# A change to a kernel

A Trainium2 kernel in raw Bass. Each change is traced through the code before it is run; then its result is given, and at the end why.

## The inputs

From the reference program:

~~~python
kernel_name = 'mk_adj_resnorm_d1_adj_r2_fb7ef5'
~~~

The reference program's inputs, by name, type and shape:

~~~text
x: float32 [128, 128, 384]
adj: float32 [128, 128, 128]
L0_gnn_Wl: float32 [2, 384, 384]
L0_gnn_bl: float32 [2, 384]
L0_gnn_Ws: float32 [2, 384, 384]
L0_gnn_bs: float32 [2, 384]
L0_gnn_Wr: float32 [2, 384, 384]
L0_gnn_br: float32 [2, 384]
L0_gnn_ln_w: float32 [2, 384]
L0_gnn_ln_b: float32 [2, 384]
~~~

## The kernel

This version passes the check below. Parts that the changes do not touch are left out, as marked.

~~~python
from contextlib import ExitStack
import concourse.bass as bass
from concourse import mybir
F32 = mybir.dt.float32
F32R = mybir.dt.float32r
ALU = mybir.AluOpType
ACT = mybir.ActivationFunctionType
AX = mybir.AxisListType
P = 128
B = 32
UP, LOW, SELF = range(3)
HI, LO = range(2)
TERMS = [(HI, HI), (LO, HI), (HI, LO)]
NEGMAX, EXPSUM, ADJSUM, DENOM, DIAG, COLS = range(6)
ATTN_EPS = 1e-10
GNN_EPS = 1e-12
OUT_EPS = 1e-5
MOST = 3.4e38
def graph_block(nc: bass.Bass, xT: bass.AP, x: bass.AP, adj: bass.AP, WT: bass.AP, bias: bass.AP,
# ... lines 20 to 30 stand in the diff
        def bank(name, shape):
            return ctx.enter_context(nc.psum_tensor(name, shape, F32))
        def sem(name):
            return ctx.enter_context(nc.semaphore(name))
        w_raw = sb("w_raw", [P, 2, 3, C, D])
        w = sb("w", [P, 2, 3, 2, C, D], F32R)
        bias_all = sb("bias_all", [P, 2, 3, D])
        gain1 = sb("gain1", [P, C])
        shift1 = sb("shift1", [P, C])
        gain2 = sb("gain2", [P, D])
        shift2 = sb("shift2", [P, D])
        ident = sb("ident", [P, P])
        ident_r = sb("ident_r", [P, P], F32R)
        sides = sb("sides", [P, 2, P])
        neg_half = sb("neg_half", [P, 1])
        xt_raw = sb("xt_raw", [P, 2, C, N])
        xn = sb("xn", [P, 2, D])
        adj_tile = [sb("adj_layer1", [P, 2, N]), sb("adj_layer2", [P, 2, N])]
        hT = [sb("hT_layer1", [P, 2, 2, C, N], F32R), sb("hT_layer2", [P, 2, 2, C, N], F32R)]
        cross = [sb(f"cross{k}", [P, N], F32R) for k in (1, 2)]
        U = [sb(f"scores{k}", [P, N]) for k in (1, 2)]
        A = [sb(f"attn{k}", [P, N]) for k in (1, 2)]
# ... lines 53 to 60 stand in the diff
        proj_split = [sb(f"proj_split{k}", [P, 2, 2, D], F32R) for k in (1, 2)]
        gathered = sb("gathered", [P, D])
        normed = sb("normed", [P, D])
        stats6 = sb("stats6", [P, 3, 6])
        rows = [sb(f"rows{k}", [P, 2, COLS]) for k in (1, 2)]
        y = sb("y", [P, D])
        moments = sb("moments", [P, 3, 2])
        neg_mean = sb("neg_mean", [P, 3])
        eps_units = [sb(f"eps_units{k}", [P, 2]) for k in (1, 2)]
        veps = sb("veps", [P, 3])
        rstd = sb("rstd", [P, 3])
        nbias = sb("nbias", [P, 3])
        o = sb("o", [P, 2, D])
        p_proj = bank("p_proj", [P, 3, 512])
        p_gather = [bank("p_gather1", [P, 512]), bank("p_gather2", [P, 512])]
        p_score = [bank("p_score1", [P, 4, N]), bank("p_score2", [P, 4, N])]
        E = [p_score[0][:, 2, :], p_score[1][:, 2, :]]
# ... lines 78 to 85 stand in the diff
        s_w = [[sem(f"s_w{k}_{name}") for name in ("up", "low", "self")] for k in (1, 2)]
        s_bias = [sem("s_bias1"), sem("s_bias2")]
        s_const = sem("s_const")
        s_xt = [sem("s_xt_even"), sem("s_xt_odd")]
# ... lines 90 to 97 stand in the diff
        s_ident_r = sem("s_ident_r")
        s_ident_p = sem("s_ident_p")
        s_w_hi = [[sem(f"s_w_hi{k}_{name}") for name in ("up", "low", "self")] for k in (1, 2)]
        s_w_lo = [sem("s_w_lo1"), sem("s_w_lo2")]
        def per_layer(name):
            return [sem(f"{name}1"), sem(f"{name}2")]
        s_hi = per_layer("s_hi")
        s_lo = per_layer("s_lo")
        s_parts = per_layer("s_parts")
        s_score = per_layer("s_score")
        s_cross = per_layer("s_cross")
        s_negmax = per_layer("s_negmax")
# ... lines 110 to 116 stand in the diff
        s_side = per_layer("s_side")
        s_side_hi = per_layer("s_side_hi")
        s_side_lo = per_layer("s_side_lo")
        s_proj = per_layer("s_proj")
        s_self = per_layer("s_self")
        s_biased = per_layer("s_biased")
        s_self_biased = per_layer("s_self_biased")
        s_proj_hi = per_layer("s_proj_hi")
        s_proj_lo = per_layer("s_proj_lo")
        s_gather = per_layer("s_gather")
        s_whole = per_layer("s_whole")
        s_stats = per_layer("s_stats")
        s_moments = per_layer("s_moments")
        s_veps = per_layer("s_veps")
        s_rstd = per_layer("s_rstd")
        s_nbias = sem("s_nbias")
        s_normed = sem("s_normed")
        s_rows_blocks = sem("s_rows_blocks")
        s_normedT = sem("s_normedT")
        s_relu = sem("s_relu")
        s_scaled = sem("s_scaled")
        s_shifted = sem("s_shifted")
        s_y = sem("s_y")
        s_y_stats = sem("s_y_stats")
        s_y_moments = sem("s_y_moments")
        s_y_rstd = sem("s_y_rstd")
        s_y_nbias = sem("s_y_nbias")
        s_y_veps = sem("s_y_veps")
        s_o = sem("s_o")
        def live(i, b):
            return not isinstance(i, int) or 0 <= b < G
        def done(eng, s, b):
            if not isinstance(b, int) or b >= 0:
                eng.wait_ge(s, b + 1)
# ... lines 151 to 167 stand in the diff
            eng.wait_ge(s, count)
        def low_projections(op, eng, k, b):
            done(eng, s_proj_hi[k], b)
# ... lines 171 to 177 stand in the diff
            for i in range(FIRST):
                iteration(i, i % 2)
            with eng.Fori(FIRST, LAST - UNROLL + 1, UNROLL) as i:
                for n in range(UNROLL):
                    iteration(i + n, n % 2)
            for i in range(LAST, END):
                iteration(i, i % 2)
        def col(tile, slot, k):
            return tile[:, slot, k:k + 1]
        block = ctx.enter_context(nc.Block())
        @block.sync
        def _(sp):
            for b in (0, 1, 2):
                if b == 2:
                    done(sp, s_lo[0], 0)
                sp.dma_start(xt_raw[:, b % 2], xT[b]).then_inc(s_xt[b % 2], 16)
                if b == 0:
                    for which in range(3):
                        sp.dma_start(w_raw[:, 0, which], WT[0, :, which]).then_inc(s_w[0][which], 16)
                if b < 2:
                    sp.dma_start(adj_tile[0][:, b], adj[b]).then_inc(s_adj[0][b], 16)
                if b == 1:
                    sp.dma_start(bias_all[:, 0], bias[0].partition_broadcast(P)).then_inc(s_bias[0], 16)
                    for which in range(3):
                        sp.dma_start(w_raw[:, 1, which], WT[1, :, which]).then_inc(s_w[1][which], 16)
                    sp.dma_start(bias_all[:, 1], bias[1].partition_broadcast(P)).then_inc(s_bias[1], 16)
                    sp.dma_start(gain1[:], gain_cols).then_inc(s_const, 16)
# ... lines 205 to 259 stand in the diff
        @block.tensor
        def _(pe):
            def score_step(k, slot, n):
                return nc.tensor.matmul(p_score[k][:, HI:LO + 1, :], hT[k][:, slot, HI, n, :],
                                        hT[k][:, slot, HI:LO + 1, n, :], start=(n == 0), stop=(n == C - 1))
            def project_step(k, slot, which, n):
                c, (mv, st) = n // 3, TERMS[n % 3]
                return nc.tensor.matmul(p_proj[:, which, 0:D], hT[k][:, slot, st, c, :],
                                        w[:, k, which, mv, c, :], start=(n == 0), stop=(n == 8))
            def project_and_score(i, k, b, slot, other, b_other, slot_other, b_before, first, last_part,
# ... lines 270 to 274 left out
                for n in range(18):
                    if project:
                        if isinstance(b, int) and b == 0 and n % 3 == 0:
                            pe.wait_ge(s_w_lo[k], n // 3 + 1)
                        last = project_step(k, slot, UP + n // 9, n % 9)
                    if score and n == first:
                        done(pe, s_lo[other], b_other)
                        done(pe, s_diag[other], b_other - 1)
                    if score and n >= first and (n - first) % 2 == 0 and (n - first) // 2 < C:
                        step = score_step(other, slot_other, (n - first) // 2)
                        if (n - first) // 2 == C - 1:
                            step.then_inc(s_parts[other], 1)
                    if b_gather is not None and n == 16:
                        gather(k, b_gather)
                    if score and n == last_part:
                        done(pe, s_cross[other], b_other)
                        nc.tensor.matmul(p_score[other][:, HI, :], cross[other][:], ident_r[:], start=False,
# ... lines 292 to 299 stand in the diff
                        pe.wait_ge(s_w_lo[k], 3 * C)
                    for n in range(9):
                        last = project_step(k, slot, SELF, n)
                    last.then_inc(s_self[k], 1)
            def gather(k, b):
                done(pe, s_side_lo[k], b)
                done(pe, s_proj_lo[k], b)
                done(pe, s_whole[0] if k == 0 else s_y, b - 1)
                for side in (UP, LOW):
                    for n, (mv, st) in enumerate(TERMS):
                        last = nc.tensor.matmul(p_gather[k][:, 0:D], AT_split[k][:, st, side, :],
                                                proj_split[k][:, mv, side, :],
                                                start=(side == UP and n == 0), stop=(side == LOW and n == 2))
                last.then_inc(s_gather[k], 1)
# ... lines 314 to 334 stand in the diff
        @block.vector
        def _(dve):
            def row_moments(k, b, slot):
                done(dve, s_gather[k], b)
                done(dve, s_diag[k], b)
                nc.vector.scalar_tensor_tensor(
                    out=ctx_rows[k], in0=proj[k][:, SELF, :], scalar=col(rows[k], slot, DIAG),
                    in1=p_gather[k][:, 0:D], op0=ALU.mult, op1=ALU.add).then_inc(s_whole[k], 1)
                done(dve, s_whole[k], b)
                nc.vector.bn_stats(stats6[:, k], ctx_rows[k]).then_inc(s_stats[k], 1)
                done_apart(dve, s_stats[k], b)
                nc.vector.bn_aggr(moments[:, k], stats6[:, k]).then_inc(s_moments[k], 1)
            def row_variance(k, b, slot):
                done(dve, s_moments[k], b)
                done(dve, s_denom2[k], b)
                return nc.vector.tensor_scalar(veps[:, k:k + 1], eps_units[k][:, slot:slot + 1], GNN_EPS,
                                               moments[:, k, 1:2], ALU.mult, ALU.add)
            def normalise_layer1(i, q):
                row_moments(0, i - 1, q)
                row_variance(0, i - 1, q)
# ... lines 355 to 361 stand in the diff
                                               op1=ALU.mult).then_inc(s_scaled, 1)
            def output_rows(i, p):
                b = i - 4
                done(dve, s_rstd[1], b)
                done(dve, s_scaled, b)
                nc.vector.scalar_tensor_tensor(out=ctx_rows[1], in0=ctx_rows[1], scalar=rstd[:, 1:2],
                                               in1=shift2[:], op0=ALU.mult, op1=ALU.add).then_inc(s_shifted, 1)
                done(dve, s_shifted, b)
                moved(dve, s_xn, b, p)
                done(dve, s_o, b - 1)
                nc.vector.scalar_tensor_tensor(out=y[:], in0=ctx_rows[1], scalar=0.0,
                                               in1=xn[:, p, :], op0=ALU.max,
                                               op1=ALU.add).then_inc(s_y, 1)
                done(dve, s_y, b)
                nc.vector.bn_stats(stats6[:, 2], y[:]).then_inc(s_y_stats, 1)
                done_apart(dve, s_y_stats, b)
                nc.vector.bn_aggr(moments[:, 2], stats6[:, 2]).then_inc(s_y_moments, 1)
                done(dve, s_y_moments, b)
                nc.vector.tensor_scalar(veps[:, 2:3], moments[:, 2, 1:2], OUT_EPS, None, ALU.add)
                nc.vector.tensor_scalar(neg_mean[:, 2:3], moments[:, 2, 0:1], -1.0, None,
                                        ALU.mult).then_inc(s_y_veps, 1)
            def low_rows(b, slot):
                done(dve, s_hi[1], b)
                nc.vector.tensor_tensor(hT[1][:, slot, LO], relu_T, hT[1][:, slot, HI].bitcast(F32),
                                        ALU.subtract).then_inc(s_lo[1], 1)
            def add_bias(k, b, sides_too):
                if isinstance(b, int) and b == 0:
                    dve.wait_ge(s_bias[k], 16)
                if sides_too:
                    done(dve, s_proj[k], b)
                    nc.vector.tensor_tensor(proj[k][:, UP:LOW + 1, :], p_proj[:, UP:LOW + 1, 0:D],
                                            bias_all[:, k, UP:LOW + 1, :], ALU.add).then_inc(s_biased[k], 1)
                else:
                    done(dve, s_self[k], b)
                    nc.vector.tensor_tensor(proj[k][:, SELF, :], p_proj[:, SELF, 0:D],
                                            bias_all[:, k, SELF, :], ALU.add).then_inc(s_self_biased[k], 1)
            def scaled_scores(k, b, slot):
# ... lines 399 to 419 stand in the diff
                dve.wait_ge(s_w_hi[k][which], 1)
                nc.vector.tensor_tensor(w[:, k, which, LO], w_raw[:, k, which],
                                        w[:, k, which, HI].bitcast(F32), ALU.subtract).then_inc(s_w_lo[k], C)
# ... lines 423 to 428 left out
            for c in range(C):
# ... lines 430 to 432 left out
                                        w[:, 0, UP, HI, c].bitcast(F32), ALU.subtract).then_inc(s_w_lo[0], 1)
            low_weights(0, LOW)
# ... lines 435 to 489 stand in the diff
        @block.scalar
        def _(act):
            def cross_scores(k, b):
                done(act, s_parts[k], b)
                nc.scalar.activation(cross[k][:], p_score[k][:, LO, :], ACT.Copy).then_inc(s_cross[k], 1)
            def exponentials(k, b, slot):
                done(act, s_negmax[k], b)
                nc.scalar.activation(E[k], U[k][:], ACT.Exp, bias=col(rows[k], slot, NEGMAX),
                                     scale=-1.0, accum_out=col(rows[k], slot, EXPSUM)).then_inc(s_exp[k], 1)
            def high_sides(k, b):
                done(act, s_side[k], b)
                done(act, s_gather[k], b - 1)
                nc.scalar.activation(AT_split[k][:, HI], AT[k][:], ACT.Copy).then_inc(s_side_hi[k], 1)
            def high_projections(k, b):
                done(act, s_biased[k], b)
                nc.scalar.activation(proj_split[k][:, HI], proj[k][:, UP:LOW + 1, :],
                                     ACT.Copy).then_inc(s_proj_hi[k], 1)
            def normalise(which, rows_in, rows_out, s_rows):
# ... lines 508 to 521 stand in the diff
                                                bias=shift1[:, c:c + 1], scale=gain1[:, c:c + 1])
                last.then_inc(s_relu, 1)
# ... lines 524 to 533 stand in the diff
                nc.scalar.activation(hT[0][:, slot, HI], xt_raw[:, slot], ACT.Copy).then_inc(s_hi[0], 1)
            def high_weights(k, which):
# ... lines 536 to 538 left out
            high_input(0, 0)
            cross_scores(0, 0)
# ... lines 541 to 579 stand in the diff
                if isinstance(i, int) and i == 1:
                    high_weights(1, SELF)
# ... lines 582 to 590 stand in the diff
                nc.gpsimd.tensor_tensor(AT_split[k][:, LO], AT[k][:], AT_split[k][:, HI].bitcast(F32),
                                        ALU.subtract).then_inc(s_side_lo[k], 1)
# ... lines 593 to 595 left out
            def negative_bias(which):
                return nc.gpsimd.tensor_tensor(nbias[:, which:which + 1], neg_mean[:, which:which + 1],
                                               rstd[:, which:which + 1], ALU.mult)
            def deviation_layer1(b):
                done(pool, s_veps[0], b)
# ... lines 601 to 603 left out
            def deviation_layer2(b):
                done(pool, s_veps[1], b)
                reciprocal_root(1).then_inc(s_rstd[1], 1)
            def deviation_output(b):
                done(pool, s_y_veps, b)
# ... lines 609 to 621 stand in the diff
                                        ALU.subtract).then_inc(s_lo[0], 1)
            nc.gpsimd.memset(ident[:], 0.0).then_inc(s_setup, 1)
            nc.gpsimd.memset(sides[:], 1.0).then_inc(s_setup, 1)
# ... lines 625 to 628 left out
            nc.gpsimd.affine_select(out=sides[:, UP, :], in_=sides[:, UP, :], compare_op=ALU.is_gt, fill=0.0,
                                    base=0, pattern=[[-1, P]], channel_multiplier=1).then_inc(s_setup, 1)
            nc.gpsimd.affine_select(out=sides[:, LOW, :], in_=sides[:, LOW, :], compare_op=ALU.is_gt,
                                    fill=0.0, base=0, pattern=[[1, P]],
# ... lines 633 to 674 stand in the diff
    import concourse.bacc as bacc
    from concourse.bass_utils import run_bass_kernel_spmd
    G, N, D = x.shape
    C = D // P
    W = np.stack([L0_gnn_Wl, L0_gnn_Wr, L0_gnn_Ws], axis=1)
    W = W.reshape(2, 3, D, C, P).transpose(0, 4, 1, 3, 2)
    arrays = {
        "xT": np.asarray(x).reshape(G, N, C, P).transpose(0, 3, 2, 1),
        "x": x,
        "adj": adj,
        "WT": W,
        "bias": np.stack([L0_gnn_bl, L0_gnn_br, L0_gnn_bs], axis=1),
        "gain_cols": np.asarray(L0_gnn_ln_w)[0].reshape(C, P).T,
        "shift_cols": np.asarray(L0_gnn_ln_b)[0].reshape(C, P).T,
# ... lines 689 to 699 left out
~~~

## The check

Each version is built for the chip and then run in the instruction-level simulator with its race detector on. The run must end, and the outputs must be finite and agree with the reference within bounds. A version can fail by a data race, a semaphore race, a deadlock, NaN or inf, wrong values, a read of memory that it has not written, or a refusal by the build. The simulator fills memory that was never written with NaN and refuses most reads of bytes that still belong to an earlier tile.

## Change 1, to the kernel above

~~~diff
--- before.py
+++ after.py
@@ -20,11 +20,11 @@
                 gain_cols: bass.AP, shift_cols: bass.AP, gain_row: bass.AP, shift_row: bass.AP, out: bass.AP):
     G, N, D = x.shape
     C = D // P
-    assert N == P and D == C * P and G % 4 == 0 and G >= 12
+    assert N == P and D == C * P and G % 4 == 0 and G >= 16
     SCALE = float(D) ** -0.5
-    FIRST, LAST = 4, G - 4
+    FIRST, LAST = 8, G - 4
     UNROLL = 4
-    END = G + 4
+    END = G + 5
     with ExitStack() as ctx:
         def sb(name, shape, dtype=F32):
             return ctx.enter_context(nc.sbuf_tensor(name, shape, dtype))
@@ -53,8 +53,8 @@
         diag_scratch = [sb(f"diag_scratch{k}", [P, N]) for k in (1, 2)]
         AT = [sb(f"attnT{k}", [P, 2, N]) for k in (1, 2)]
         AT_split = [sb(f"attnT_split{k}", [P, 2, 2, N], F32R) for k in (1, 2)]
-        A_blocks = [sb(f"attn_blocks{k}", [P, N]) for k in (1, 2)]
-        AT_whole = [sb(f"attnT_whole{k}", [P, N]) for k in (1, 2)]
+        A_blocks = sb("attn_blocks", [P, 2, 2, N])
+        AT_whole = sb("attnT_whole", [P, 2, N])
         rows_blocks = sb("rows_blocks", [P, D])
         rowsT = sb("rowsT", [P, C, N])
         proj = [sb(f"proj{k}", [P, 3, D]) for k in (1, 2)]
@@ -78,8 +78,7 @@
         p_rows = bank("p_rows", [P, 4, N])
         p_attnT = p_rows[:, 3, :]
         ident_p = [p_score[0][:, 3, :], p_score[1][:, 3, :]]
-        attn_mem = [[nc.dram_tensor(f"attn_mem{k}_{slot}", (P, N), F32, kind="Internal").ap()
-                     for slot in range(2)] for k in (1, 2)]
+        attn_mem = [nc.dram_tensor(f"attn_mem_{slot}", (P, 2, N), F32, kind="Internal").ap() for slot in range(2)]
         rows_mem = [nc.dram_tensor(f"rows_mem_{slot}", (P, D), F32, kind="Internal").ap() for slot in range(2)]
         ctx_rows = [gathered[:], p_gather[1][:, 0:D]]
         relu_T = p_rows[:, 0:C, :]
@@ -90,8 +89,8 @@
         s_xn = [sem("s_xn_even"), sem("s_xn_odd")]
         s_adj = [[sem("s_adj1_even"), sem("s_adj1_odd")], [sem("s_adj2_even"), sem("s_adj2_odd")]]
         s_out = [sem("s_out_even"), sem("s_out_odd")]
-        s_attn_out = [[sem(f"s_attn_out{k}_{name}") for name in ("even", "odd")] for k in (1, 2)]
-        s_attn_in = [[sem(f"s_attn_in{k}_{name}") for name in ("even", "odd")] for k in (1, 2)]
+        s_attn_out = [sem("s_attn_out_even"), sem("s_attn_out_odd")]
+        s_attn_in = [sem("s_attn_in_even"), sem("s_attn_in_odd")]
         s_rows_out = [sem("s_rows_out_even"), sem("s_rows_out_odd")]
         s_rows_in = [sem("s_rows_in_even"), sem("s_rows_in_odd")]
         s_setup = sem("s_setup")
@@ -110,7 +109,6 @@
         s_exp = per_layer("s_exp")
         s_attn = per_layer("s_attn")
         s_diag = per_layer("s_diag")
-        s_denom = per_layer("s_denom")
         s_denom2 = per_layer("s_denom2")
         s_attn_blocks = per_layer("s_attn_blocks")
         s_attnT = sem("s_attnT")
@@ -151,17 +149,16 @@
         def moved(eng, pair, b, slot):
             if not isinstance(b, int) or b >= 0:
                 eng.wait_ge(pair[slot], (b - slot) * 8 + 16)
-        def moved_and_done(eng, pair, b, slot, s):
-            count, moves = b, (b - slot) * 8 + 16
-            if not isinstance(b, int):
-                count, moves = eng.snap(count), eng.snap(moves)
-            if not isinstance(b, int) or b >= 1:
-                eng.wait_ge(s, count)
-            eng.wait_ge(pair[slot], moves)
-        def gathered_in(eng, pair, b, slot):
-            eng.wait_ge(pair[slot], (b - slot) * 32 + 64)
-        def direct(i, b):
+        def attn_moves(i, slot):
+            return (i - slot) * 8 + 16
+        def direct(i, k, b):
+            return isinstance(i, int) and (b == 0 if k == 0 else G - 2 <= b < G)
+        def direct_rows(i, b):
             return isinstance(i, int) and b == G - 1
+        def attn_layers(i):
+            first = 0 if live(i, i + 1) and not direct(i, 0, i + 1) else 1
+            last = 2 if live(i, i - 3) and not direct(i, 1, i - 3) else 1
+            return first, last
         def done_apart(eng, s, b):
             count = b + 1 if isinstance(b, int) else eng.snap(b + 1)
             eng.wait_ge(s_setup, 5)
@@ -171,7 +168,7 @@
             op.tensor_tensor(proj_split[k][:, LO], proj[k][:, UP:LOW + 1, :],
                              proj_split[k][:, HI].bitcast(F32), ALU.subtract).then_inc(s_proj_lo[k], 1)
         def last_graph(i):
-            return isinstance(i, int) and i == G + 1
+            return isinstance(i, int) and i == G + 2
         def by_vector(i, k, b):
             return isinstance(i, int) and (0 <= b < 2 if k == 0 else G - 2 <= b < G)
         def run(eng, iteration):
@@ -205,55 +202,73 @@
                     sp.dma_start(shift1[:], shift_cols).then_inc(s_const, 16)
                     sp.dma_start(gain2[:], gain_row.partition_broadcast(P)).then_inc(s_const, 16)
                     sp.dma_start(shift2[:], shift_row.partition_broadcast(P)).then_inc(s_const, 16)
-            def store_attn(k, b, slot):
-                done(sp, s_attn_blocks[k], b)
-                sp.dma_start(attn_mem[k][slot], A_blocks[k][:]).then_inc(s_attn_out[k][slot], 16)
-            def load_attn(k, b, slot):
-                moved_and_done(sp, s_attn_out[k], b, slot, s_side[k])
-                blocks = attn_mem[k][slot].rearrange("(r a) (s b) -> s a r b", a=B, b=B)
+            def store_attn(i, slot):
+                first, last = attn_layers(i)
+                blocks1, blocks2 = i + 1, i - 2
+                if not isinstance(i, int):
+                    blocks1, blocks2 = sp.snap(blocks1), sp.snap(blocks2)
+                if first == 0:
+                    sp.wait_ge(s_attn_blocks[0], blocks1)
+                if last == 2:
+                    sp.wait_ge(s_attn_blocks[1], blocks2)
+                if first < last:
+                    sp.dma_start(attn_mem[slot][:, first:last], A_blocks[:, slot, first:last]).then_inc(
+                        s_attn_out[slot], 16)
+            def load_attn(i, slot):
+                first, last = attn_layers(i)
+                if first == last:
+                    return
+                moves, cut1, cut2 = attn_moves(i, slot), i + 1, i - 3
+                if not isinstance(i, int):
+                    moves, cut1, cut2 = sp.snap(moves), sp.snap(cut1), sp.snap(cut2)
+                sp.wait_ge(s_attn_out[slot], moves)
+                if first == 0:
+                    sp.wait_ge(s_side[0], cut1)
+                if last == 2 and (not isinstance(i, int) or i >= 4):
+                    sp.wait_ge(s_side[1], cut2)
+                blocks = attn_mem[slot].rearrange("(r a) k (s b) -> s a k r b", a=B, b=B)
                 for s in range(4):
-                    sp.dma_start(AT_whole[k][s * B:(s + 1) * B, :].rearrange("a (r b) -> a r b", b=B),
-                                 blocks[s]).then_inc(s_attn_in[k][slot], 16)
+                    sp.dma_start(AT_whole[s * B:(s + 1) * B, first:last, :].rearrange("a k (r b) -> a k r b", b=B),
+                                 blocks[s][:, first:last]).then_inc(s_attn_in[slot], 16)
             def store_rows(b, slot):
                 done(sp, s_rows_blocks, b)
                 sp.dma_start(rows_mem[slot], rows_blocks[:]).then_inc(s_rows_out[slot], 16)
             def load_rows(b, slot):
-                moved_and_done(sp, s_rows_out, b, slot, s_relu)
+                moves, read = (b - slot) * 8 + 16, b
+                if not isinstance(b, int):
+                    moves, read = sp.snap(moves), sp.snap(read)
+                sp.wait_ge(s_rows_out[slot], moves)
+                if not isinstance(b, int) or b >= 1:
+                    sp.wait_ge(s_relu, read)
                 blocks = rows_mem[slot].rearrange("(r a) (c s b) -> s a c r b", a=B, b=B, c=C)
                 for s in range(4):
                     sp.dma_start(rowsT[s * B:(s + 1) * B, :, :].rearrange("a c (r b) -> a c r b", b=B),
                                  blocks[s]).then_inc(s_rows_in[slot], 16)
-            store_attn(0, 0, 0)
+            done(sp, s_diag[0], 0)
             sp.dma_start(adj_tile[0][:, 0], adj[2]).then_inc(s_adj[0][0], 16)
             def iteration(i, p):
                 q = 1 - p
-                if live(i, i):
-                    load_attn(0, i, p)
                 if live(i, i + 3):
                     done(sp, s_lo[0], i + 1)
                     sp.dma_start(xt_raw[:, q], xT[i + 3]).then_inc(s_xt[q], 16)
-                if live(i, i - 1) and not direct(i, i - 1):
+                if live(i, i - 1):
+                    done(sp, s_attn[1], i - 3)
+                    sp.dma_start(adj_tile[1][:, q], adj[i - 1]).then_inc(s_adj[1][q], 16)
+                if live(i, i - 1) and not direct_rows(i, i - 1):
                     store_rows(i - 1, q)
-                if live(i, i - 2) and not direct(i, i - 2):
-                    store_attn(1, i - 2, p)
-                if live(i, i - 1) and not direct(i, i - 1):
+                store_attn(i, p)
+                if live(i, i - 3):
+                    done(sp, s_y, i - 5)
+                    sp.dma_start(xn[:, q], x[i - 3]).then_inc(s_xn[q], 16)
+                if live(i, i - 1) and not direct_rows(i, i - 1):
                     load_rows(i - 1, q)
-                if live(i, i):
-                    done(sp, s_attn[1], i - 2)
-                    sp.dma_start(adj_tile[1][:, p], adj[i]).then_inc(s_adj[1][p], 16)
-                if live(i, i - 2):
-                    done(sp, s_y, i - 4)
-                    sp.dma_start(xn[:, p], x[i - 2]).then_inc(s_xn[p], 16)
-                if live(i, i - 2) and not direct(i, i - 2):
-                    load_attn(1, i - 2, p)
+                load_attn(i, p)
                 if live(i, i + 3):
                     done(sp, s_attn[0], i + 1)
                     sp.dma_start(adj_tile[0][:, q], adj[i + 3]).then_inc(s_adj[0][q], 16)
-                if live(i, i + 1):
-                    store_attn(0, i + 1, q)
-                if live(i, i - 4):
-                    done(sp, s_o, i - 4)
-                    sp.dma_start(out[i - 4], o[:, p]).then_inc(s_out[p], 16)
+                if live(i, i - 5):
+                    done(sp, s_o, i - 5)
+                    sp.dma_start(out[i - 5], o[:, q]).then_inc(s_out[q], 16)
             run(sp, iteration)
             moved(sp, s_out, G - 2, 0)
             moved(sp, s_out, G - 1, 1)
@@ -292,8 +307,10 @@
                                          stop=True, skip_group_check=True).then_inc(s_score[other], 1)
                 if project:
                     last.then_inc(s_proj[k], 1)
-                    if k == 1 and direct(i, b):
+                    if direct(i, k, b):
                         done(pe, s_attn[k], b)
+                        if k == 1:
+                            done(pe, s_lo[1], G - 1)
                         nc.tensor.transpose(p_attnT, A[k][:], ident[:]).then_inc(s_attnT, 1)
                     done(pe, s_self_biased[before], b_last)
                     if isinstance(b, int) and b == 0:
@@ -314,21 +331,24 @@
             pe.wait_ge(s_setup, 5)
             pe.wait_ge(s_ident_r, 1)
             pe.wait_ge(s_ident_p, 2)
-            project_and_score(-1, 1, -3, 1, 0, 0, 0, -1, 0, 14)
+            project_and_score(-1, 1, -4, 1, 0, 0, 0, -1, 0, 14)
             def iteration(i, p):
                 q = 1 - p
                 if last_graph(i):
-                    project_and_score(i, 1, i - 2, p, 1, i - 2, p, i, 0, 14, i - 3)
+                    project_and_score(i, 1, i - 3, q, 1, G, 0, i, 0, 14, i - 4)
                     return
-                project_and_score(i, 0, i, p, 1, i - 2, p, i - 3, 4, 16)
-                if live(i, i - 3):
-                    gather(1, i - 3)
-                if live(i, i - 1) and direct(i, i - 1):
+                late = isinstance(i, int) and (i == 0 or i >= G)
+                first, last_part = (10, 17) if late else (0, 14)
+                project_and_score(i, 0, i, p, 0, i + 1, q, i - 4, first, last_part)
+                if live(i, i - 4):
+                    gather(1, i - 4)
+                project_and_score(i, 1, i - 3, q, 1, i - 2, p, i, first, last_part)
+                if live(i, i - 1) and direct_rows(i, i - 1):
                     done(pe, s_normed, i - 1)
+                    done(pe, s_lo[1], i - 2)
                     for c in range(C):
                         last = nc.tensor.transpose(relu_T[:, c, :], normed[:, c * P:(c + 1) * P], ident[:])
                     last.then_inc(s_normedT, 1)
-                project_and_score(i, 1, i - 2, p, 0, i + 1, q, i, 0, 8)
                 if live(i, i):
                     gather(0, i)
             run(pe, iteration)
@@ -355,7 +375,7 @@
                 nc.vector.tensor_scalar(neg_mean[:, 0:1], moments[:, 0, 0:1], -1.0, None,
                                         ALU.mult).then_inc(s_veps[0], 1)
             def centre_layer2(i):
-                if isinstance(i, int) and i == 3:
+                if isinstance(i, int) and i == 4:
                     dve.wait_ge(s_const, 64)
                 nc.vector.scalar_tensor_tensor(out=ctx_rows[1], in0=ctx_rows[1], scalar=moments[:, 1, 0:1],
                                                in1=gain2[:], op0=ALU.subtract,
@@ -399,21 +419,23 @@
                 nc.vector.tensor_tensor_reduce(U[k][:], p_score[k][:, HI, :], cross[k][:].bitcast(F32), -SCALE,
                                                MOST, ALU.add, ALU.min,
                                                col(rows[k], slot, NEGMAX)).then_inc(s_negmax[k], 1)
-            def mask(k, b, slot, apart=False):
+            def mask(i, k, b, slot):
                 done(dve, s_exp[k], b)
                 moved(dve, s_adj[k], b, slot)
                 nc.vector.tensor_tensor_reduce(A[k][:], E[k], adj_tile[k][:, slot, :], 1.0, 0.0, ALU.mult,
                                                ALU.add, col(rows[k], slot, ADJSUM)).then_inc(s_attn[k], 1)
                 done(dve, s_attn[k], b)
-                if not apart:
-                    nc.vector.transpose(A_blocks[k][:], A[k][:]).then_inc(s_attn_blocks[k], 1)
+                if not direct(i, k, b):
+                    nc.vector.transpose(A_blocks[:, 1 - slot, k], A[k][:]).then_inc(s_attn_blocks[k], 1)
+            def diagonal(k, b, slot):
+                done(dve, s_attn[k], b)
                 nc.vector.tensor_tensor_reduce(diag_scratch[k][:], A[k][:], ident_p[k], 1.0, 0.0, ALU.mult,
                                                ALU.add, col(rows[k], slot, DIAG)).then_inc(s_diag[k], 1)
             def block_rows(b):
                 done(dve, s_normed, b)
                 nc.vector.transpose(rows_blocks[:], normed[:]).then_inc(s_rows_blocks, 1)
             def cut_sides(k, b):
-                done(dve, s_attnT, 0)
+                done(dve, s_attnT, 0 if k == 0 else b - G + 3)
                 nc.vector.tensor_tensor(AT[k][:], p_attnT.unsqueeze(1).broadcast_to([P, 2, N]), sides[:],
                                         ALU.mult).then_inc(s_side[k], 1)
             def low_weights(k, which):
@@ -435,55 +457,59 @@
             done(dve, s_score[0], 0)
             scaled_scores(0, 0, 0)
             low_weights(0, SELF)
-            mask(0, 0, 0)
+            mask(0, 0, 0, 0)
+            diagonal(0, 0, 0)
             def iteration(i, p):
                 q = 1 - p
                 if live(i, i - 1):
                     normalise_layer1(i, q)
-                if live(i, i - 4):
-                    output_rows(i, p)
-                if last_graph(i):
-                    add_bias(1, i - 2, True)
                 if live(i, i - 2):
-                    done(dve, s_score[1], i - 2)
-                if live(i, i - 1) and not direct(i, i - 1):
-                    block_rows(i - 1)
-                if live(i, i - 2):
-                    scaled_scores(1, i - 2, p)
+                    low_rows(i - 2, p)
+                if live(i, i - 3):
+                    mask(i, 1, i - 3, q)
+                if live(i, i + 1):
+                    done(dve, s_score[0], i + 1)
+                if live(i, i - 3):
+                    diagonal(1, i - 3, q)
+                if live(i, i + 1):
+                    scaled_scores(0, i + 1, q)
                 if live(i, i):
                     add_bias(0, i, True)
-                if live(i, i - 2):
-                    mask(1, i - 2, p, direct(i, i - 2))
+                if live(i, i) and direct(i, 0, i):
+                    cut_sides(0, i)
+                if live(i, i - 1) and not direct_rows(i, i - 1):
+                    block_rows(i - 1)
+                if live(i, i + 1):
+                    mask(i, 0, i + 1, q)
+                    diagonal(0, i + 1, q)
                 if live(i, i):
                     add_bias(0, i, False)
                 if by_vector(i, 0, i):
                     low_projections(nc.vector, dve, 0, i)
                 if isinstance(i, int) and i == 1:
                     low_weights(1, LOW)
-                if live(i, i - 1) and direct(i, i - 1):
-                    low_rows(i - 1, q)
                 if last_graph(i):
-                    cut_sides(1, i - 2)
-                if live(i, i - 3):
-                    row_moments(1, i - 3, q)
-                if live(i, i + 1):
-                    done(dve, s_score[0], i + 1)
-                if live(i, i - 3):
-                    row_variance(1, i - 3, q).then_inc(s_veps[1], 1)
-                if live(i, i + 1):
-                    scaled_scores(0, i + 1, q)
-                if live(i, i - 3):
+                    add_bias(1, i - 3, True)
+                    cut_sides(1, i - 3)
+                    add_bias(1, i - 3, False)
+                    low_projections(nc.vector, dve, 1, i - 3)
+                if live(i, i - 4):
+                    row_moments(1, i - 4, p)
+                    row_variance(1, i - 4, p).then_inc(s_veps[1], 1)
                     centre_layer2(i)
-                if live(i, i + 1):
-                    mask(0, i + 1, q)
-                if live(i, i - 2) and not last_graph(i):
-                    add_bias(1, i - 2, True)
-                if live(i, i - 1) and not direct(i, i - 1):
-                    low_rows(i - 1, q)
+                    output_rows(i, p)
                 if live(i, i - 2):
-                    add_bias(1, i - 2, False)
-                if by_vector(i, 1, i - 2):
-                    low_projections(nc.vector, dve, 1, i - 2)
+                    done(dve, s_score[1], i - 2)
+                if live(i, i - 3) and not last_graph(i):
+                    add_bias(1, i - 3, True)
+                if live(i, i - 2):
+                    scaled_scores(1, i - 2, p)
+                if live(i, i - 3) and not last_graph(i):
+                    if direct(i, 1, i - 3):
+                        cut_sides(1, i - 3)
+                    add_bias(1, i - 3, False)
+                    if by_vector(i, 1, i - 3):
+                        low_projections(nc.vector, dve, 1, i - 3)
                 if isinstance(i, int) and i < 2:
                     low_weights(1, UP if i == 0 else SELF)
             run(dve, iteration)
@@ -508,14 +534,14 @@
                 nc.scalar.activation(rows_out, rows_in, ACT.Identity, bias=nbias[:, which:which + 1],
                                      scale=rstd[:, which:which + 1]).then_inc(s_rows, 1)
             def relu_rows(i, b, slot):
-                if isinstance(i, int) and i == 1:
+                if isinstance(i, int) and b == 0:
                     act.wait_ge(s_const, 64)
                 done(act, s_lo[1], b - 1)
-                if direct(i, b):
+                if direct_rows(i, b):
                     done(act, s_normedT, 0)
                     rows_in = relu_T
                 else:
-                    gathered_in(act, s_rows_in, b, slot)
+                    act.wait_ge(s_rows_in[slot], (b - slot) * 32 + 64)
                     rows_in = rowsT[:]
                 for c in range(C):
                     last = nc.scalar.activation(relu_T[:, c, :], rows_in[:, c, :], ACT.Relu,
@@ -524,10 +550,14 @@
                 done(act, s_relu, b)
                 done(act, s_self[1], b - 2)
                 nc.scalar.activation(hT[1][:, slot, HI], relu_T, ACT.Copy).then_inc(s_hi[1], 1)
-            def finish(i, p):
-                moved(act, s_out, i - 6, p)
-                done(act, s_y_nbias, i - 4)
-                normalise(2, y[:], o[:, p, :], s_o)
+            def squared_denominators(k, b, slot):
+                done(act, s_attn[k], b)
+                nc.scalar.activation(eps_units[k][:, slot:slot + 1], col(rows[k], slot, EXPSUM), ACT.Square,
+                                     bias=col(rows[k], slot, ADJSUM), scale=ATTN_EPS).then_inc(s_denom2[k], 1)
+            def finish(i, q):
+                moved(act, s_out, i - 7, q)
+                done(act, s_y_nbias, i - 5)
+                normalise(2, y[:], o[:, q, :], s_o)
             def high_input(b, slot):
                 moved(act, s_xt, b, slot)
                 done(act, s_self[0], b - 2)
@@ -541,39 +571,41 @@
             high_weights(0, LOW)
             high_weights(0, SELF)
             exponentials(0, 0, 0)
+            squared_denominators(0, 0, 0)
             def iteration(i, p):
                 q = 1 - p
+                if isinstance(i, int) and i == 0:
+                    high_input(1, 1)
+                if live(i, i - 2):
+                    relu_rows(i, i - 2, p)
                 if live(i, i + 1):
-                    high_input(i + 1, q)
-                if live(i, i - 3) and not direct(i, i - 3):
-                    high_sides(1, i - 3)
-                if live(i, i - 2) and not last_graph(i):
-                    cross_scores(1, i - 2)
+                    cross_scores(0, i + 1)
+                if live(i, i - 4):
+                    high_sides(1, i - 4)
                 if live(i, i - 1):
                     done(act, s_nbias, i - 1)
-                    if not direct(i, i - 1):
+                    if not direct_rows(i, i - 1):
                         done(act, s_rows_blocks, i - 2)
                     normalise(0, gathered[:], normed[:], s_normed)
-                if live(i, i - 1) and direct(i, i - 1):
-                    relu_rows(i, i - 1, q)
-                if live(i, i - 2) and last_graph(i):
-                    cross_scores(1, i - 2)
-                if live(i, i - 2):
-                    exponentials(1, i - 2, p)
+                if live(i, i + 1):
+                    exponentials(0, i + 1, q)
                 if live(i, i):
                     high_sides(0, i)
                     high_projections(0, i)
-                if live(i, i - 4):
-                    finish(i, p)
+                if live(i, i + 2):
+                    high_input(i + 2, p)
                 if live(i, i + 1):
-                    cross_scores(0, i + 1)
-                    exponentials(0, i + 1, q)
-                if live(i, i - 1) and not direct(i, i - 1):
-                    relu_rows(i, i - 1, q)
+                    squared_denominators(0, i + 1, q)
+                if live(i, i - 3):
+                    squared_denominators(1, i - 3, q)
+                if live(i, i - 5):
+                    finish(i, q)
                 if live(i, i - 2):
-                    high_projections(1, i - 2)
-                if live(i, i - 2) and direct(i, i - 2):
-                    high_sides(1, i - 2)
+                    cross_scores(1, i - 2)
+                if live(i, i - 3):
+                    high_projections(1, i - 3)
+                if live(i, i - 2):
+                    exponentials(1, i - 2, p)
                 if isinstance(i, int) and i == 0:
                     high_weights(1, UP)
                     high_weights(1, LOW)
@@ -582,9 +614,8 @@
             run(act, iteration)
         @block.gpsimd
         def _(pool):
-            def cut_sides(k, b, slot):
-                gathered_in(pool, s_attn_in[k], b, slot)
-                nc.gpsimd.tensor_tensor(AT[k][:], AT_whole[k][:].unsqueeze(1).broadcast_to([P, 2, N]), sides[:],
+            def cut_sides(k, b):
+                nc.gpsimd.tensor_tensor(AT[k][:], AT_whole[:, k].unsqueeze(1).broadcast_to([P, 2, N]), sides[:],
                                         ALU.mult).then_inc(s_side[k], 1)
             def low_sides(k, b):
                 done(pool, s_side_hi[k], b)
@@ -609,13 +640,6 @@
                 reciprocal_root(2).then_inc(s_y_rstd, 1)
                 done(pool, s_y_rstd, b)
                 negative_bias(2).then_inc(s_y_nbias, 1)
-            def denominator(k, b, slot):
-                r = rows[k]
-                nc.gpsimd.tensor_scalar(col(r, slot, DENOM), col(r, slot, EXPSUM), ATTN_EPS,
-                                        col(r, slot, ADJSUM), ALU.mult, ALU.add).then_inc(s_denom[k], 1)
-                done(pool, s_denom[k], b)
-                nc.gpsimd.tensor_tensor(eps_units[k][:, slot:slot + 1], col(r, slot, DENOM),
-                                        col(r, slot, DENOM), ALU.mult).then_inc(s_denom2[k], 1)
             def low_input(b, slot):
                 done(pool, s_hi[0], b)
                 nc.gpsimd.tensor_tensor(hT[0][:, slot, LO], xt_raw[:, slot], hT[0][:, slot, HI].bitcast(F32),
@@ -633,42 +657,32 @@
                                     channel_multiplier=-1).then_inc(s_setup, 1)
             pool.wait_ge(s_setup, 5)
             low_input(0, 0)
-            done(pool, s_attn[0], 0)
-            denominator(0, 0, 0)
             def iteration(i, p):
                 q = 1 - p
-                if live(i, i - 3):
-                    if not direct(i, i - 3):
-                        low_sides(1, i - 3)
+                if isinstance(i, int) and i == 0:
+                    low_input(1, 1)
+                if live(i, i - 4) and not by_vector(i, 1, i - 4):
+                    low_projections(nc.gpsimd, pool, 1, i - 4)
+                if attn_layers(i - 1)[0] < attn_layers(i - 1)[1]:
+                    pool.wait_ge(s_attn_in[q], attn_moves(i - 1, q) * 4)
+                if live(i, i - 4) and not direct(i, 1, i - 4):
+                    cut_sides(1, i - 4)
                 if live(i, i - 1):
                     deviation_layer1(i - 1)
-                if live(i, i - 3) and not by_vector(i, 1, i - 3):
-                    low_projections(nc.gpsimd, pool, 1, i - 3)
-                if live(i, i):
-                    cut_sides(0, i, p)
-                if live(i, i + 1):
-                    low_input(i + 1, q)
-                if live(i, i - 2):
-                    done(pool, s_attn[1], i - 2)
+                if live(i, i - 4):
+                    low_sides(1, i - 4)
+                if live(i, i) and not direct(i, 0, i):
+                    cut_sides(0, i)
+                if live(i, i - 5):
+                    deviation_output(i - 5)
                 if live(i, i):
                     low_sides(0, i)
-                if live(i, i - 4):
-                    deviation_output(i - 4)
-                if live(i, i - 2):
-                    denominator(1, i - 2, p)
                 if live(i, i) and not by_vector(i, 0, i):
                     low_projections(nc.gpsimd, pool, 0, i)
-                if live(i, i - 3):
-                    deviation_layer2(i - 3)
-                if live(i, i + 1):
-                    done(pool, s_attn[0], i + 1)
-                if live(i, i - 2):
-                    if direct(i, i - 2):
-                        low_sides(1, i - 2)
-                    else:
-                        cut_sides(1, i - 2, p)
-                if live(i, i + 1):
-                    denominator(0, i + 1, q)
+                if live(i, i - 4):
+                    deviation_layer2(i - 4)
+                if live(i, i + 2):
+                    low_input(i + 2, p)
             run(pool, iteration)
 def kernel(x, adj, L0_gnn_Wl, L0_gnn_bl, L0_gnn_Ws, L0_gnn_bs, L0_gnn_Wr, L0_gnn_br, L0_gnn_ln_w, L0_gnn_ln_b):
     import numpy as np
~~~

### Trace

1. Hunks in order.
 - Bounds: `FIRST` 8, `G >= 16`, `END = G + 5`.
 - `A_blocks` becomes [P,2,2,N], `AT_whole` [P,2,N], `attn_mem` one DRAM pair by slot.
 - `s_attn_out` and `s_attn_in` become one pair shared by both layers; `s_denom` goes.
 - New helpers: `attn_moves`, `direct(i,k,b)`, `direct_rows`, `attn_layers`; `last_graph` is now i = G+2.
 - SP: one joint attention store and load, later slots for adj, x and out.
 - PE: layer 2 projection moves to graph i-3, its gather to i-4; transposes wait on `s_lo[1]`.
 - DVE: reordered body, `mask` split from `diagonal`.
 - ACT: `squared_denominators` new, reordered body.
 - Pool: `denominator` removed, reordered body.

2. Counts of the joint store. Trip 0: `attn_layers(0)` gives (0,1); the blocks wait is `i + 1` = 1. Graph 0 is direct, so graph 1 makes the first increment of `s_attn_blocks[0]`: match. Trip 3 gives (0,2), layer 2 wait 1, graph 0 of layer 2: match. Trip 8 waits 9 and 6, for graphs 9 and 5: match. Trips G-1 and G give (1,2); trip G+1 gives (1,1), no DMA. Stores on slot p reach (i-p)*8+16: trip 0 gives 16, trip 2 gives 32. Four loads make 64 and 128, and Pool waits `attn_moves(i - 1, q) * 4`, the same numbers.

3. Does a load overwrite `AT_whole` too soon? `load_attn(i)` waits `s_side[0] >= i+1` (graph i cut) and `s_side[1] >= i-3` (graph i-4 cut). At i = 3 layer 2 is written for the first time. The tail trips write layer 2 only and keep that wait. The same waits put the next slot use behind Pool's wait on the old one, so no `s_attn_in` count is filled early.

4. Is `A_blocks[:, p]` rewritten while trip i-2 still stores it? DVE at trip i begins with `row_moments(0, i - 1)`, which waits for a gather depending on `s_attn_in` of `load_attn(i-2)`, which waited for the store. For layer 2, `row_moments(1, i-5)` at trip i-1 gives the same chain. The slots agree: `1 - slot` with slot q is p in both masks.

5. Removed `denominator`: `squared_denominators` computes Square(1e-10*EXPSUM + ADJSUM) on ACT after `s_attn`, whose DVE increment follows `s_exp`. Both columns are complete, and ScalarE accepts pointer biases. `row_variance` still waits `s_denom2`. Closed.

6. Cycle check, middle trip. PE's first call needs `s_lo[0]` of i+1, made by Pool at the end of i-1. `gather(1, i-4)` needs Pool's `low_sides(1, i-4)`, which needs ACT's `high_sides(1, i-4)`, behind `relu_rows(i-2)` (rows loaded at SP trip i-1) and `cross_scores(0, i+1)` (PE's first call). The second call needs `s_lo[1]` of i-2 and `s_diag[1]` of i-3; DVE reaches both after the first call's score. No cycle appears. At trip 0, `high_input(1, 1)` and `low_input(1, 1)` supply graph 1, and the score steps fall at n = 10, 12, 14, the cross at 17.

7. Bank of `p_rows`. For k = 1 the attention transpose waits `s_lo[1]` of G-1, so ACT and DVE have left `relu_T`; the row transpose waits `s_lo[1]` of G-2. The second attention transpose waits `s_attn[1]` of G-1, which DVE makes after its cut of G-2. Closed.

8. `AT[1]` at the tail: at G+2 DVE's `cut_sides(1, G-1)` comes before `row_moments(1, G-2)`. Are graph G-2's sides still being read? PE issues `gather(k, b_gather)` at n = 16 with `s_side_lo` awaited, and only later the transpose that brings `s_attnT` to 3. The cut waits for 3, so the readers are finished.

9. The same trip, `proj[1]`. DVE at i = G+2 runs `add_bias(1, i - 3, True)`, `cut_sides(1, i - 3)`, `add_bias(1, i - 3, False)`, `low_projections(...)`, and after these `row_moments(1, i - 4, p)`. There is one `proj` of [P,3,D] per layer. The third call writes `proj[k][:, SELF, :]` for graph G-1. `row_moments` then reads `in0=proj[k][:, SELF, :]` for graph G-2, whose self rows were put there at G+1. Could `add_bias(..., False)` still fall after the read? It is in the same in-order queue and ahead of it. In the old body it stood after `row_moments`; on trips below G+2 it still does. So graph G-2 takes the wrong self rows.

10. Is that read at least ordered behind the write? The write increments `s_self_biased[1]` to G. `row_moments(1, G-2)` waits `s_gather[1] >= G-1` and `s_diag[1] >= G-1`. That gather was issued by PE before the self projection of G-1, so it says nothing of the bias write. `low_projections` between them waits `s_proj_hi[1]`, which follows `s_biased[1]`, the sides increment made before the self write. No wait covers `s_self_biased[1]` at G. The Trainium skill's page "VectorE: DVE Perf Modes" says the DRAIN does not make a same-engine read-after-write safe, though one intervening DVE op removed the staleness it measured on silicon.

11. Does an intervening instruction serve as ordering in the check? The kernel itself puts waits on DVE's own increments before DVE rereads: `done(dve, s_whole[k], b)`, `done(dve, s_y, b)`, and `done(dve, s_diag[k], b)` in `row_moments`, far from its producer. On normal trips the self bias is covered through PE: it waits `s_self_biased[1]` of i-4 and then issues `gather(1, i-4)`. Only the last graph lacks such a path.

12. Remaining places. `proj_split[1]` at G+2 is rewritten after `s_proj`, which follows the G-2 gather. `p_gather[1]` is held by `s_y` of b-1. Load slots for `xn`, `adj_tile[1]` and `o` are q with graphs i-3, i-1 and i-5, each of parity q. These close.

13. Forecast. The G+2 order on DVE is certain on every schedule: an unordered same-engine read after write of `proj[1][:, SELF, :]`, with another graph's rows as its content. The race detector should meet it during the run, before outputs are compared; without that report the output of graph G-2 would be wrong. A data race is the first expected failure, wrong values the alternative.

Verdict before the run: it fails with a data race (chance of passing: 4 in 100).

### Result

The version failed with a data race.

~~~text
RaceCondition: Single-core race (core 0)
READ(proj1) without proper synchronization with prior op WRITE(proj1) which is DVE instruction #63, but this READ is only synchronized with DVE instructions through #59.
Prior Instruction I-2211 : DVE TensorTensor wait:S[s_self1]>=3 out=[dt.float32@proj1_set+768:[[1152, 128], [1, 384]]] in=[dt.float32@p_proj_set+1024:[[1536, 128], [1, 384]], dt.float32@bias_all_set+768:[[2304, 128], [1, 384]]] op=AluOpType.add  update:S[s_self_biased1]++1
Current Instruction I-2216 : DVE TensorScalarPtr wait:S[s_diag1]>=3 out=[dt.float32@gathered_set:[[384, 128], [1, 384]]] in=[dt.float32@proj1_set+768:[[1152, 128], [1, 384]], dt.float32@rows1_set+4:[[10, 128], [1, 1]], dt.float32@p_gather1_set:[[512, 128], [1, 384]]] op0=AluOpType.mult reverse0=False op1=AluOpType.add reverse1=False apply_transpose=False is_tensor_scalar_addr=False is_scalar_tensor_tensor=True is_tensor_tensor_scan=False negate_second_output=False  update:S[s_whole1]++1
~~~

## Trying a fix

`proj1` is layer 1, not the layer of steps 9-10. Write I-2211 (#63) waits `s_self1` >= 3: `add_bias(0, 2, False)`, trip 2. Read I-2216 waits `s_diag1` >= 3: `row_moments(0, 2)`, trip 3, covered only through #59. Moving layer 2 to `i - 3` makes trip 2's second PE call project graph -1, so its `s_self_biased` wait (likely layer 1's graph 2; `b_last` is left out) vanishes before `gather(0, 2)`. Graphs 0 and 1 have DVE's later `s_proj_lo`; graph 2 uses Pool's. A direct wait in `row_moments` covers both layers. Steps 9-10 remain: at G+2 the self rows of G-1 replace those of G-2 too early. Moving that add and its low projections behind `output_rows` mends it.

~~~diff
--- before.py
+++ after.py
@@ -357,4 +357,5 @@
             def row_moments(k, b, slot):
                 done(dve, s_gather[k], b)
+                done(dve, s_self_biased[k], b)
                 done(dve, s_diag[k], b)
                 nc.vector.scalar_tensor_tensor(
@@ -492,6 +493,4 @@
                     add_bias(1, i - 3, True)
                     cut_sides(1, i - 3)
-                    add_bias(1, i - 3, False)
-                    low_projections(nc.vector, dve, 1, i - 3)
                 if live(i, i - 4):
                     row_moments(1, i - 4, p)
@@ -499,4 +498,7 @@
                     centre_layer2(i)
                     output_rows(i, p)
+                if last_graph(i):
+                    add_bias(1, i - 3, False)
+                    low_projections(nc.vector, dve, 1, i - 3)
                 if live(i, i - 2):
                     done(dve, s_score[1], i - 2)
~~~

The wait asks for b+1 self-bias increments, all earlier in DVE's own queue, so it orders the read and cannot deadlock. At G+2 the gather of G-2 precedes `s_proj`, and `output_rows` needs only older work; the gather of G-1 comes a trip later and waits for the moved low projections. No space is added. The main risk is another race in the reordered prologue or tail, hidden because the run stopped at trip 3. Chance of passing: 73 in 100.

The patched version passed the check.

The run confirms that the added wait closes the reported race and that the patched version, with the move at G+2, shows no second failure in the check; the patched version was not run on a chip. It is a real wait, redundant for most graphs. The same wait in PE's `gather` would also serve. The move at G+2 was not tested alone; it delays graph G-1's self add and low projections behind `output_rows`. The reading of `b_last` rests on left-out lines.

## Why change 1 failed

The rule is the detector's: a DVE read needs an explicit drain or a wait that reaches its DVE producer, directly or through another engine's wait, on an increment of that instruction or of a later DVE compute instruction. `diagonal(0, 2, q)` ran in trip 1, before the self add, so `s_diag` gives no cover.

Before the change graph 2 had at least two covers. `mask(0, 3, 1)` stood after `add_bias(0, 2, False)` in trip 2, and its `done(dve, s_attn[k], b)` waited for an increment made after the self add. PE's second call likely gave another. The change moved the mask ahead of the self add and took the projection out of that call, so both went. From graph 3 the PE wait is back, on the same reading of `b_last`.

At G+2 the rule is one of content: the self rows of G-2 must be read before those of G-1 replace them.

On a chip, `scaled_scores(1, 0, 0)` lies between the two on the in-order queue. The Trainium skill's "VectorE: DVE Perf Modes" measured that one intervening DVE op removes the staleness, so this pair is likely a checker objection only.

The trace in hindsight. The forecast was right, but through a wrong cause: step 13 placed the race on `proj[1]` at G+2, while the run stopped on layer 1, graph 2.

Step 10 found the missing `s_self_biased` wait in `row_moments`, yet only for layer 2. Step 11 is false: "Only the last graph lacks such a path"; layer 1's graph 2 lacks one too. PE's second call projects only from trip 3, and `by_vector` ends at graph 1 for layer 1. The trace also did not weigh the move of `mask(0, i + 1)` ahead of the self add. Step 6 misplaces one point: DVE runs `low_rows(i - 2, p)` before `done(dve, s_score[0], i + 1)`, so of the two increments only `s_diag[1]` of i-3 comes after the first call's score; its finding of no cycle is unaffected.

Step 9's fault is real by the code: graph G-1's self rows overwrite graph G-2's before the read. No run shows it. The patched version lacks it, since it moves `add_bias(1, i - 3, False)` behind `row_moments`.

To carry over. When a pipeline stage is delayed by a trip, list the waits inside its guarded call and check, for each layer, the start-up trips where that call no longer runs. Compare them with the range of graphs that a special case such as `by_vector` covers. When an engine's body is reordered, also list the waits on its own increments that moved ahead of a producer.
